# A change to a kernel

A Trainium2 kernel in raw Bass for eight cores. Each change is traced through the code before it is run; then its result is given, and at the end why.

## The inputs

From the reference program:

~~~python
kernel_name = 'mk_seq_preln_d1_jaxref_1024_4457af'
def setup_inputs(seed: int = 0):
    np.random.seed(seed)
    _w = jnp.asarray
    def _L0_attn_setup():
        import jax, jax.numpy as jnp
        import numpy as np
        from jax import lax
        DIM = 1024
        B, N = (4, 4096)
        def _rmsnorm(x, gamma):
            scale = jnp.asarray(x.shape[-1], x.dtype) ** 0.5
            norm = jnp.sqrt(jnp.sum(x * x, axis=-1, keepdims=True))
            return x / jnp.maximum(norm, 1e-12) * scale * gamma
        key = jax.random.key(seed)
        k1, k2 = jax.random.split(key)
        x = jax.random.normal(k1, (B, N, DIM), dtype=jnp.float32)
        w_qkva = jax.random.normal(k2, (3 * DIM, DIM), dtype=jnp.float32) * DIM ** (-0.5)
        gamma = jnp.ones((DIM,), dtype=jnp.float32)
        return {'x': x, 'w_qkva': w_qkva, 'gamma': gamma}
    _L0_attn_in = _L0_attn_setup()
    def _L0_ffn_setup():
        import jax, jax.numpy as jnp
        import numpy as np
        B, S, D, E, H = (4, 4096, 1024, 8, 128)
        key = jax.random.key(seed)
        ks = jax.random.split(key, 7)
        s_in = 1.0 / np.sqrt(D)
        s_h = 1.0 / np.sqrt(H)
        return {'x': jax.random.normal(ks[0], (B, S, D), dtype=jnp.float32), 'W1': jax.random.normal(ks[1], (E, D, H), dtype=jnp.float32) * s_in, 'b1': jax.random.normal(ks[2], (E, H), dtype=jnp.float32) * s_in, 'W2': jax.random.normal(ks[3], (E, H, D), dtype=jnp.float32) * s_h, 'b2': jax.random.normal(ks[4], (E, D), dtype=jnp.float32) * s_h, 'Wg': jax.random.normal(ks[5], (D, E), dtype=jnp.float32) * s_in, 'bg': jax.random.normal(ks[6], (E,), dtype=jnp.float32) * s_in}
    _L0_ffn_in = _L0_ffn_setup()
    _d = {
        "L0_attn_x": _L0_attn_in["x"],
        "L0_attn_w_qkva": _L0_attn_in["w_qkva"],
        "L0_attn_gamma": _L0_attn_in["gamma"],
        "L0_ffn_W1": _L0_ffn_in["W1"],
        "L0_ffn_b1": _L0_ffn_in["b1"],
        "L0_ffn_W2": _L0_ffn_in["W2"],
        "L0_ffn_b2": _L0_ffn_in["b2"],
        "L0_ffn_Wg": _L0_ffn_in["Wg"],
        "L0_ffn_bg": _L0_ffn_in["bg"],
    }
    _x0 = _d["L0_attn_x"]
    _d["L0_attn_x"] = jax.random.normal(jax.random.fold_in(jax.random.key(seed), 1), (8, 2048, 1024), dtype=_x0.dtype)
    del _x0
    return _d
~~~

## The kernel

This version passes the check below.

~~~python
import contextlib
import numpy as np
import concourse.bass as bass
import concourse.mybir as mybir
from concourse.bass_utils import run_bass_kernel_spmd
F32 = mybir.dt.float32
BF16 = mybir.dt.bfloat16
I32 = mybir.dt.int32
ALU = mybir.AluOpType
AF = mybir.ActivationFunctionType
AX = mybir.AxisListType
D = 1024
KC = 8
E = 8
H = 128
T = 2048
TC = 512
NCH = T // TC
NT = TC // 128
class Lane:
    def __init__(self, sem):
        self.sem = sem
        self.n = 0
        self.q = []
        self.met = {}
    def _waits(self, after):
        out = []
        for tok in after:
            if tok is None:
                continue
            sem, val = tok
            if self.met.get(sem, 0) < val:
                self.met[sem] = val
                out.append((sem, val))
        return out
    def do(self, fn, *after, tick=True):
        waits = self._waits(after)
        if tick:
            self.n += 1
        sem = self.sem
        def run(eng):
            for s, v in waits:
                eng.wait_ge(s, v)
            ins = fn(eng)
            if tick:
                ins.then_inc(sem, 1)
        self.q.append(run)
        return (sem, self.n)
    def dma(self, fn, chan, *after):
        waits = self._waits(after)
        chan.n += 16
        sem = chan.sem
        def run(eng):
            for s, v in waits:
                eng.wait_ge(s, v)
            fn(eng).then_inc(sem, 16)
        self.q.append(run)
        return (sem, chan.n)
    def wait(self, *after):
        waits = self._waits(after)
        def run(eng):
            for s, v in waits:
                eng.wait_ge(s, v)
        self.q.append(run)
class Chan:
    def __init__(self, sem):
        self.sem = sem
        self.n = 0
def build_program():
    nc = bass.Bass("TRN2", target_bir_lowering=False)
    din = lambda n, s: nc.dram_tensor(n, s, F32, kind="ExternalInput").ap()
    xd = din("xd", [NCH, 128, KC * TC])
    xt = din("xt", [NCH, 128, NT * D])
    wqd = din("wqd", [KC, 128, 3 * KC * 128])
    w1d = din("w1d", [128, E * KC * 128])
    w2d = din("w2d", [128, KC * E * 128])
    wgd = din("wgd", [128, KC * 128])
    b2d = din("b2d", [E, D])
    gamd = din("gamd", [128, KC])
    b1d = din("b1d", [32, E * H])
    nmd = din("nmd", [128, 1])
    bgd = din("bgd", [128, E])
    idd = din("idd", [128, 128])
    outd = nc.dram_tensor("outd", [NCH, 128, KC * TC], F32, kind="ExternalOutput").ap()
    gscr = nc.dram_tensor("gscr", [NCH, E, TC], BF16, kind="Internal").ap()
    stack = contextlib.ExitStack()
    with stack:
        sb = lambda n, s, dt: stack.enter_context(nc.sbuf_tensor(n, s, dt))
        wq = sb("wq", [128, KC, 3, KC, 128], BF16)
        w1 = sb("w1", [128, E, KC, 128], BF16)
        w2 = sb("w2", [128, KC, E, 128], BF16)
        wgx = sb("wgx", [128, KC, 128], BF16)
        w1b = sb("w1b", [128, E, 128], BF16)
        b2p = sb("b2p", [128, D], BF16)
        sele = sb("sele", [128, 128], BF16)
        selw = sb("selw", [128, 128], BF16)
        ones = sb("ones", [128, 128], BF16)
        ident = sb("ident", [128, 128], F32)
        identb = sb("identb", [128, 128], BF16)
        gam = sb("gam", [128, KC], F32)
        nm = sb("nm", [128, 1], F32)
        bgr = sb("bgr", [128, E], F32)
        wgs = sb("wgs", [128, E], F32)
        xb = [sb(f"xb{i}", [128, KC, TC], F32) for i in range(2)]
        xtok = sb("xtok", [128, NT, D], F32)
        xn = sb("xn", [128, NT, D], BF16)
        pb = [sb(f"pb{i}", [128, KC, TC], BF16) for i in range(3)]
        h1g = sb("h1g", [128, E, TC], BF16)
        grep = sb("grep", [128, E, TC], BF16)
        NSQ = 3
        sqr = [sb(f"sqr{i}", [128, TC], BF16) for i in range(NSQ)]
        asig = [sb(f"asig{i}", [128, TC], F32) for i in range(2)]
        NSC = 4
        sc = [sb(f"sc{i}", [128, TC], F32) for i in range(NSC)]
        rowsb = sb("rowsb", [128, TC], F32)
        gro = [sb(f"gro{i}", [128, TC], BF16) for i in range(2)]
        carry = sb("carry", [128, KC], F32)
        tm = sb("tm", [128, NT, 128], F32)
        tmi = sb("tmi", [128, NT, 10], F32)
        s8 = sb("s8", [128, NT, E], F32)
        u8 = sb("u8", [128, NT, E], F32)
        hi2 = sb("hi2", [128, NT, 2], BF16)
        vv = sb("vv", [128, NT], F32)
        aa = sb("aa", [128, NT], F32)
        bb = sb("bb", [128, NT], F32)
        rr = sb("rr", [128, NT], F32)
        r2 = sb("r2", [128, NT], F32)
        va = sb("va", [128, NT], F32)
        r1 = sb("r1", [128, NT], F32)
        nb1 = sb("nb1", [128, NT], F32)
        warm = sb("warm", [128, 2], F32)
        bst = sb("bst", [128, NT, 2, 6], F32)
        mv = sb("mv", [128, NT, 2], F32)
        h_of = [pb[0], pb[1], pb[1], pb[1]]
        xbf_of = [pb[2], pb[0], pb[2], pb[0]]
        ps = [stack.enter_context(nc.psum_tensor(f"ps{i}", [128, TC], F32)) for i in range(8)]
        NRING = 5
        psT = ps[7]
        psR = [ps[5], ps[6]]
        sem = lambda n: stack.enter_context(nc.semaphore(n))
        PE, ACT, DVE, POOL, SP = [Lane(sem(f"s_{n}")) for n in ("pe", "act", "dve", "pool", "sp")]
        chan = lambda n: Chan(sem(n))
        ms = {}
        ms["warm"] = DVE.do(lambda e: e.memset(warm[:], 1.0))
        ms["ones"] = POOL.do(lambda e: e.memset(ones[:], 1.0 / D))
        ms["se0"] = POOL.do(lambda e: e.memset(sele[:], 0.0))
        ms["sele"] = POOL.do(lambda e: e.memset(sele[:, 9:10], 1.0 / D), ms["se0"])
        ms["sw0"] = POOL.do(lambda e: e.memset(selw[:], 0.0))
        ms["selw"] = POOL.do(lambda e: e.memset(selw[:, 16:19], -1.0), ms["sw0"])
        ms["b2"] = POOL.do(lambda e: e.memset(b2p[:], 0.0))
        ms["tm"] = POOL.do(lambda e: e.memset(tm[:], 0.0))
        b1f = h1g[:].rearrange("p a b -> p (a b)").bitcast(F32)[:, 0:E * H]
        b1h = h1g[:, 4:6, :].rearrange("p a b -> p (a b)")
        ms["b1"] = POOL.do(lambda e: e.memset(b1f, 0.0))
        id_t = SP.dma(lambda e: e.dma_start(out=ident[:], in_=idd), chan("d_id"))
        xt_ch = [chan(f"d_xt{i}") for i in range(NT)]
        xt_t = {0: []}
        for i in range(NT):
            xt_t[0].append(SP.dma(lambda e, i=i: e.dma_start(
                out=xtok[:, i, :], in_=xt[0, :, i * D:(i + 1) * D]), xt_ch[i]))
        gam_t = SP.dma(lambda e: e.dma_start(out=gam[:], in_=gamd), chan("d_gam"))
        POOL.wait(xt_t[0][1])
        wq_t = [None] * KC
        def load_wq(j):
            if j == 0:
                wq_t[j] = [POOL.dma(lambda e, i=i: e.dma_start(
                    out=wq[:, 0, i], in_=wqd[0, :, i * 1024:(i + 1) * 1024]), chan(f"d_wq0{i}")) for i in range(3)]
            else:
                wq_t[j] = [POOL.dma(lambda e: e.dma_start(out=wq[:, j], in_=wqd[j]), chan(f"d_wq{j}"))] * 3
        load_wq(0)
        load_wq(1)
        wg_t = POOL.dma(lambda e: e.dma_start(out=wgx[:], in_=wgd), chan("d_wg"))
        for j in range(2, KC):
            load_wq(j)
        w1_t, w2_t = [], []
        for h in range(2):
            w1_t.append(POOL.dma(lambda e, h=h: e.dma_start(
                out=w1[:, 4 * h:4 * h + 4], in_=w1d[:, h * 4096:(h + 1) * 4096]), chan(f"d_w1{h}")))
        b2_t = POOL.dma(lambda e: e.dma_start(out=b2p[0:E, :], in_=b2d), chan("d_b2"), ms["b2"])
        for h in range(2):
            w2_t.append(POOL.dma(lambda e, h=h: e.dma_start(
                out=w2[:, 4 * h:4 * h + 4], in_=w2d[:, h * 4096:(h + 1) * 4096]), chan(f"d_w2{h}")))
        ring = {"i": 0}
        ring_free = [None] * NRING
        sc_i = {"i": 0}
        sc_free = [None] * NSC
        as_free = [None] * 2
        sq_i = {"i": 0}
        sq_free = [None] * NSQ
        psR_free = [None, None]
        gro_free = [[], []]
        xn_free = [None] * NT
        st = {"psT": None, "rowsb": None, "tm": ms["tm"], "grep": None, "h1g": None, "carry": [None] * KC}
        C = [dict(x2=[None] * KC, xbf=[None] * KC, h=[None] * KC, bn=[None] * NT, xn=[None] * NT,
                  h1g=[None] * E) for _ in range(NCH)]
        x_t = {c: [None] * KC for c in range(NCH)}
        def load_xd(c, q, *after):
            t = SP.dma(lambda e: e.dma_start(out=xb[c % 2][:, 2 * q:2 * q + 2, :],
                                             in_=xd[c, :, q * 1024:(q + 1) * 1024]), chan(f"d_xd{c}{q}"), *after)
            x_t[c][2 * q] = t
            x_t[c][2 * q + 1] = t
        def load_xt(c, i, *after):
            xt_t.setdefault(c, [None] * NT)[i] = SP.dma(lambda e: e.dma_start(
                out=xtok[:, i, :], in_=xt[c, :, i * D:(i + 1) * D]), xt_ch[i], C[c - 1]["xn"][i], *after)
        def ring_take():
            b = ring["i"] % NRING
            ring["i"] += 1
            return b
        def sc_take():
            b = sc_i["i"] % NSC
            sc_i["i"] += 1
            return b
        def newton(v, v_tok, out_ap, *out_after):
            t = DVE.do(lambda e: e.tensor_scalar(rr[:].bitcast(I32), v[:].bitcast(I32), 1, None,
                                                 ALU.arith_shift_right), v_tok)
            t = DVE.do(lambda e: e.tensor_scalar(rr[:].bitcast(I32), rr[:].bitcast(I32), -1.0, 1597463007.0,
                                                 ALU.mult, ALU.add), t)
            for it in range(3):
                t = DVE.do(lambda e: e.tensor_tensor(aa[:], rr[:], rr[:], ALU.mult), t)
                t = DVE.do(lambda e: e.scalar_tensor_tensor(bb[:], aa[:], -0.5, v[:], ALU.mult, ALU.mult), t)
                if it < 2:
                    t = DVE.do(lambda e: e.scalar_tensor_tensor(rr[:], bb[:], 1.5, rr[:], ALU.add, ALU.mult), t)
                else:
                    t = DVE.do(lambda e: e.scalar_tensor_tensor(out_ap, bb[:], 1.5, rr[:], ALU.add, ALU.mult),
                               t, *out_after)
                if it == 0:
                    yield t
            yield t
        def ln1_bn(c, i):
            for h in range(2):
                t = DVE.do(lambda e, h=h: e.bn_stats(bst[:, i, h, :], xtok[:, i, h * TC:(h + 1) * TC]), xt_t[c][i])
            C[c]["bn"][i] = DVE.do(lambda e: e.bn_aggr(mv[:, i, :], bst[:, i, :, :].rearrange("p a b -> p (a b)")), t)
        def ln1_small(c):
            t = DVE.do(lambda e: e.tensor_scalar_max(va[:], mv[:, :, 1], 9.765625e-33), C[c]["bn"][NT - 1])
            for t in newton(va, t, r1[:], C[c - 1]["xn"][NT - 1]):
                yield
            C[c]["r1"] = DVE.do(lambda e: e.scalar_tensor_tensor(nb1[:], mv[:, :, 0], -1.0, r1[:],
                                                                 ALU.mult, ALU.mult), t)
            yield
        def ln1_norm(c, i):
            C[c]["xn"][i] = ACT.do(lambda e: e.activation(xn[:, i, :], xtok[:, i, :], AF.Identity,
                                                          bias=nb1[:, i:i + 1], scale=r1[:, i:i + 1]),
                                   C[c]["r1"], xn_free[i])
        def ln1_turn(c, kp):
            b = ring_take()
            pbf = ps[b][:].bitcast(BF16)
            dst = h_of[c]
            for k in (2 * kp, 2 * kp + 1):
                for i in range(NT):
                    off = (k % 2) * TC + i * 128
                    t = PE.do(lambda e, k=k, i=i, off=off: e.matmul(
                        pbf[:, off:off + 128], xn[:, i, k * 128:(k + 1) * 128], identb[:],
                        start=True, stop=True, is_transpose=True),
                        C[c]["xn"][i], ms["identb"], ring_free[b] if (k % 2 == 0 and i == 0) else None,
                        tick=(k % 2 == 1 and i == NT - 1))
            for k in (2 * kp, 2 * kp + 1):
                ev = ACT.do(lambda e, k=k: e.activation(dst[:, k, :], pbf[:, (k % 2) * TC:(k % 2 + 1) * TC], AF.Copy,
                                                        scale=gam[:, k:k + 1]), t, gam_t,
                            C[c - 1].get("pe_q") if c >= 2 else None)
                C[c]["h"][k] = ev
            ring_free[b] = ev
            if kp == 3:
                for i in range(NT):
                    xn_free[i] = t
        def ln2_small(psT_tok):
            bc = lambda ap: ap.unsqueeze(2).broadcast_to([128, NT, E])
            t0 = DVE.do(lambda e: e.tensor_copy(tmi[:], psT[:].rearrange("p (t m) -> p t m", m=128)[:, :, 0:10]),
                        psT_tok)
            st["psT"] = t0
            t = DVE.do(lambda e: e.tensor_tensor(aa[:], tmi[:, :, 8], tmi[:, :, 8], ALU.mult), t0)
            t = DVE.do(lambda e: e.tensor_tensor(vv[:], tmi[:, :, 9], aa[:], ALU.subtract), t)
            t = DVE.do(lambda e: e.tensor_scalar(vv[:], vv[:], 0.0, 1e-5, ALU.max, ALU.add), t)
            u = DVE.do(lambda e: e.tensor_tensor(u8[:], wgs[:].unsqueeze(1).broadcast_to([128, NT, E]),
                                                 tmi[:, :, 8:9].broadcast_to([128, NT, E]), ALU.mult), wgs_tok)
            u = DVE.do(lambda e: e.tensor_tensor(s8[:], tmi[:, :, 0:8], u8[:], ALU.subtract), u)
            yield
            for r in newton(vv, t, r2[:]):
                yield
            t = DVE.do(lambda e: e.tensor_tensor(s8[:], s8[:], bc(r2[:]), ALU.mult), r, u)
            t = DVE.do(lambda e: e.tensor_tensor(s8[:], s8[:], bgr[:].unsqueeze(1).broadcast_to([128, NT, E]),
                                                 ALU.add), t, bg_t)
            t2 = DVE.do(lambda e: e.tensor_reduce(aa[:], s8[:], AX.X, ALU.max), t)
            t = DVE.do(lambda e: e.tensor_tensor(s8[:], s8[:], bc(aa[:]), ALU.subtract), t2)
            ex = ACT.do(lambda e: e.activation(u8[:], s8[:], AF.Exp), t)
            yield
            s = DVE.do(lambda e: e.tensor_tensor(vv[:], vv[:], r2[:], ALU.mult), r)
            h = DVE.do(lambda e: e.tensor_copy(hi2[:, :, 0], tmi[:, :, 8]))
            h2 = DVE.do(lambda e: e.tensor_copy(hi2[:, :, 1], vv[:]), s)
            for col, src in ((16, 0), (18, 0), (19, 1), (21, 1)):
                DVE.do(lambda e, col=col, src=src: e.tensor_copy(tm[:, :, col], hi2[:, :, src]), h2, st["tm"])
            DVE.do(lambda e: e.tensor_tensor(tm[:, :, 17], tmi[:, :, 8], hi2[:, :, 0], ALU.subtract), h2)
            DVE.do(lambda e: e.tensor_tensor(tm[:, :, 20], vv[:], hi2[:, :, 1], ALU.subtract), h2)
            yield
            s = DVE.do(lambda e: e.tensor_reduce(aa[:], u8[:], AX.X, ALU.add), ex)
            s = DVE.do(lambda e: e.reciprocal(bb[:], aa[:]), s)
            s = DVE.do(lambda e: e.tensor_tensor(tm[:, :, 0:8], u8[:], bc(bb[:]), ALU.mult), s, st["tm"])
            st["sm"] = DVE.do(lambda e: e.tensor_tensor(tm[:, :, 8:16], tm[:, :, 0:8], bc(r2[:]), ALU.mult), s)
            yield
        def cs_step(c, k):
            b = sq_i["i"] % NSQ
            sq_i["i"] += 1
            prior = {0: None, 1: C[0].get("pe_q"), 2: C[0].get("pe_h1"), 3: C[1].get("pe_h1")}[c]
            src = xb[c % 2][:, k, :]
            t1 = ACT.do(lambda e: e.activation(xbf_of[c][:, k, :], src, AF.Copy), C[c]["x2"][k], prior)
            t2 = ACT.do(lambda e: e.activation(sqr[b][:], src, AF.Square), C[c]["x2"][k], sq_free[b])
            C[c]["xbf"][k] = t1
            C[c].setdefault("cs", {})[k] = (b, t1, t2)
        def rows_step(c, k):
            bank = c % 2
            b, t1, t2 = C[c]["cs"][k]
            PE.do(lambda e: e.matmul(psR[bank][:], wgx[:, k, :], xbf_of[c][:, k, :], start=(k == 0), stop=False),
                  t1, psR_free[bank] if k == 0 else None, wg_t, tick=False)
            t = PE.do(lambda e: e.matmul(psR[bank][:], sele[:], sqr[b][:], start=False, stop=(k == KC - 1)),
                      t2, ms["sele"])
            sq_free[b] = t
            C[c]["rows"] = t
        def rows_out(c):
            t = ACT.do(lambda e: e.activation(rowsb[:], psR[c % 2][:], AF.Copy), C[c]["rows"], st["rowsb"])
            psR_free[c % 2] = t
            C[c]["rowsb"] = t
        def fwd_transposes(c):
            for i in range(NT):
                t = PE.do(lambda e, i=i: e.matmul(psT[:, i * 128:(i + 1) * 128], rowsb[:, i * 128:(i + 1) * 128],
                                                  ident[:], start=True, stop=True, is_transpose=True),
                          C[c]["rowsb"], st["psT"], id_t, tick=(i == NT - 1))
            st["rowsb"] = t
            C[c]["fwd"] = t
        bounce_ch = {n: chan(f"d_b{n}") for n in ("go", "gi")}
        def back(c):
            for i in range(NT):
                t = PE.do(lambda e, i=i: e.matmul(psT[:, i * 128:(i + 1) * 128], tm[:, i, :],
                                                  ident[:], start=True, stop=True, is_transpose=True),
                          st["psT"], st["sm"], id_t, tick=(i == NT - 1))
            st["tm"] = t
            gb = gro[c % 2]
            ta = ACT.do(lambda e: e.activation(gb[:], psT[:], AF.Copy), t, *gro_free[c % 2])
            st["psT"] = ta
            C[c]["gro"] = ta
            go = SP.dma(lambda e: e.dma_start(out=gscr[c], in_=gb[E:2 * E, :]), bounce_ch["go"], ta)
            C[c]["gi"] = SP.dma(lambda e: e.dma_start(out=grep[:], in_=gscr[c].partition_broadcast(128)),
                                bounce_ch["gi"], go, st["grep"])
            gro_free[c % 2] = [go]
        wt = ACT.do(lambda e: e.activation(warm[:, 1:2], warm[:, 0:1], AF.Sqrt), ms["warm"])
        ms["identb"] = ACT.do(lambda e: e.activation(identb[:], ident[:], AF.Copy), id_t)
        turn_bank = [psT, psR[0], psR[1], ps[4]]
        def head_stats(i):
            ln1_bn(0, i)
            t = DVE.do(lambda e: e.tensor_scalar_max(va[:, i:i + 1], mv[:, i, 1:2], 9.765625e-33), C[0]["bn"][i])
            C[0].setdefault("sd", {})[i] = ACT.do(lambda e: e.activation(vv[:, i:i + 1], va[:, i:i + 1], AF.Sqrt), t, wt)
        def head_norm(i):
            t = DVE.do(lambda e: e.reciprocal(r1[:, i:i + 1], vv[:, i:i + 1]), C[0]["sd"][i])
            C[0]["r1"] = DVE.do(lambda e: e.scalar_tensor_tensor(nb1[:, i:i + 1], mv[:, i, 0:1], -1.0, r1[:, i:i + 1],
                                                                 ALU.mult, ALU.mult), t)
            ln1_norm(0, i)
        def head_turn(i):
            pbf = turn_bank[i][:].bitcast(BF16)
            for k in range(KC):
                t = PE.do(lambda e, k=k: e.matmul(pbf[:, k * 128:(k + 1) * 128], xn[:, i, k * 128:(k + 1) * 128],
                                                  identb[:], start=True, stop=True, is_transpose=True),
                          C[0]["xn"][i], ms["identb"], tick=(k == KC - 1))
            xn_free[i] = t
            ev = DVE.do(lambda e: e.tensor_tensor(
                h_of[0][:, :, i * 128:(i + 1) * 128], pbf.rearrange("p (k t) -> p k t", t=128),
                gam[:].unsqueeze(2).broadcast_to([128, KC, 128]), ALU.mult), t, gam_t)
            return ev
        head_stats(0)
        head_stats(1)
        head_norm(0)
        head_stats(2)
        head_norm(1)
        e0 = head_turn(0)
        head_stats(3)
        head_norm(2)
        e1 = head_turn(1)
        head_norm(3)
        e2 = head_turn(2)
        e3 = head_turn(3)
        st["psT"], psR_free[0], psR_free[1], ring_free[4] = e0, e1, e2, e3
        C[0]["h"] = [e3] * KC
        load_xd(0, 0)
        load_xt(1, 0, wq_t[0][2])
        load_xt(1, 1, wq_t[1][0])
        load_xd(0, 1)
        load_xt(1, 2, wq_t[2][0])
        load_xd(0, 2)
        load_xt(1, 3, wq_t[3][0])
        load_xd(0, 3)
        bg_t = SP.dma(lambda e: e.dma_start(out=bgr[:], in_=bgd), chan("d_bg"))
        nm_t = SP.dma(lambda e: e.dma_start(out=nm[:], in_=nmd), chan("d_nm"))
        b1_t = SP.dma(lambda e: e.dma_start(out=b1f[0:32, :], in_=b1d), chan("d_b1"), ms["b1"])
        wgs_tok = None
        def gate_sums():
            for k in range(KC):
                t = PE.do(lambda e, k=k: e.matmul(psT[:, 0:E], ones[:], wgx[:, k, 0:E], start=(k == 0),
                                                  stop=(k == KC - 1)), wg_t, ms["ones"], st["psT"], tick=(k == KC - 1))
            t = DVE.do(lambda e: e.tensor_scalar_mul(wgs[:], psT[:, 0:E], float(D)), t)
            st["psT"] = t
            return t
        w1b_tok = [None, None]
        def w1_sums(h):
            b = ring_take()
            for k in range(KC):
                t = PE.do(lambda e, k=k: e.matmul(ps[b][:], selw[:], w1[:, 4 * h:4 * h + 4, k, :], start=(k == 0),
                                                  stop=(k == KC - 1)),
                          w1_t[h], ms["selw"], ring_free[b] if k == 0 else None, tick=(k == KC - 1))
            sl = slice(h * 512, (h + 1) * 512)
            t = DVE.do(lambda e: e.tensor_tensor(b1f[:, sl], ps[b][:], b1f[:, sl], ALU.add), t, b1_t)
            ring_free[b] = t
            t = DVE.do(lambda e: e.tensor_copy(b1h[:, sl], b1f[:, sl]), t)
            w1b_tok[h] = DVE.do(lambda e: e.scalar_tensor_tensor(
                w1b[:, 4 * h:4 * h + 4, :].rearrange("p a b -> p (a b)"), b1h[:, sl], nm[:, 0:1], b1f[:, sl],
                ALU.mult, ALU.add), t, nm_t)
            st["h1g"] = w1b_tok[h]
        def phase_a(c, hooks):
            h = C[c]["h"]
            hbc = h_of[c]
            xc = xb[c % 2]
            def hook(key):
                for fn in hooks.get(key, []):
                    fn()
            def group(j):
                banks = [ring_take() for _ in range(3)]
                ba, bk, bq = banks
                mm = [None] * 3
                def proj(i):
                    for k in range(KC):
                        mm[i] = PE.do(lambda e, k=k: e.matmul(
                            ps[banks[i]][:], wq[:, j, i, k, :], hbc[:, k, :], start=(k == 0),
                            stop=(k == KC - 1)), h[k] if j == 0 else None, wq_t[j][i],
                            ring_free[banks[i]] if k == 0 else None, tick=(k == KC - 1))
                proj(0)
                asl = j % 2
                sg = ACT.do(lambda e: e.activation(asig[asl][:], ps[ba][:], AF.Sigmoid), mm[0], as_free[asl])
                ring_free[ba] = sg
                hook((j, 0))
                proj(1)
                s = sc_take()
                init = 0.0 if c == 0 else carry[:, j:j + 1]
                sn = DVE.do(lambda e: e.tensor_tensor_scan(sc[s][:], asig[asl][:], ps[bk][:], init,
                                                           ALU.mult, ALU.add),
                            sg, mm[1], sc_free[s], st["carry"][j])
                as_free[asl] = sn
                ring_free[bk] = sn
                cy = DVE.do(lambda e: e.tensor_copy(carry[:, j:j + 1], sc[s][:, TC - 1:TC]), sn)
                st["carry"][j] = cy
                hook((j, 1))
                proj(2)
                at = DVE.do(lambda e: e.tensor_tensor(sc[s][:], ps[bq][:], sc[s][:], ALU.mult), mm[2], cy)
                ring_free[bq] = at
                x2 = POOL.do(lambda e: e.tensor_tensor(xc[:, j, :], xc[:, j, :], sc[s][:], ALU.add),
                             at, x_t[c][j])
                sc_free[s] = x2
                C[c]["x2"][j] = x2
                if j == KC - 1:
                    C[c]["pe_q"] = mm[2]
                hook((j, 2))
            for j in range(KC):
                group(j)
        def phase_f(c, hooks):
            def hook(key):
                for fn in hooks.get(key, []):
                    fn()
            xc = xb[c % 2]
            gb = gro[c % 2]
            def expert(e_):
                b = ring_take()
                for k in range(KC):
                    PE.do(lambda e, k=k: e.matmul(ps[b][:], w1[:, e_, k, :], xbf_of[c][:, k, :],
                                                  start=(k == 0), stop=False),
                          C[c]["xbf"][k] if e_ == 0 else None, w1_t[e_ // 4],
                          ring_free[b] if k == 0 else None, tick=False)
                t = PE.do(lambda e: e.matmul(ps[b][:], w1b[:, e_, :], gb[:], start=False, stop=True),
                          C[c]["gro"], w1b_tok[e_ // 4])
                mt = DVE.do(lambda e: e.scalar_tensor_tensor(h1g[:, e_, :], ps[b][:], 0.0, grep[:, e_, :],
                                                             ALU.max, ALU.mult), t, C[c]["gi"], st["h1g"])
                ring_free[b] = mt
                C[c]["h1g"][e_] = mt
                C[c]["pe_h1"] = t
                if e_ == E - 1:
                    st["grep"] = mt
                hook(("h", e_))
            sts = [chan(f"d_st{c}{q}") for q in range(4)]
            step = 2 if c < NCH - 1 else 1
            C[c]["st"] = {}
            def outtile(d):
                b = ring_take()
                PE.do(lambda e: e.matmul(ps[b][:], b2p[:, d * 128:(d + 1) * 128], gb[:], start=True, stop=False),
                      C[c]["gro"], b2_t, ring_free[b], tick=False)
                for e_ in range(E):
                    t = PE.do(lambda e, e_=e_: e.matmul(ps[b][:], w2[:, d, e_, :], h1g[:, e_, :],
                                                        start=False, stop=(e_ == E - 1)),
                              C[c]["h1g"][e_], w2_t[d // 4], tick=(e_ == E - 1))
                o = DVE.do(lambda e: e.tensor_tensor(xc[:, d, :], ps[b][:], xc[:, d, :], ALU.add), t,
                           C[c]["cs"][d][1], C[c]["cs"][d][2])
                ring_free[b] = o
                if d % step == step - 1:
                    lo = d - step + 1
                    C[c]["st"][d // 2] = SP.dma(lambda e: e.dma_start(
                        out=outd[c, :, lo * TC:(d + 1) * TC], in_=xc[:, lo:d + 1, :]), sts[d // 2], o)
                if d == KC - 1:
                    st["h1g"] = t
                    gro_free[c % 2].append(t)
                if d % 2 == 1 and d > 2 and c + 2 < NCH:
                    load_xd(c + 2, d // 2 - 1, C[c]["st"][d // 2 - 1])
                hook(("y", d))
            for e_ in range(E):
                expert(e_)
            for d in range(KC):
                outtile(d)
            if c + 2 < NCH:
                load_xd(c + 2, 3, C[c]["st"][3])
        def add(hooks, key, fn):
            hooks.setdefault(key, []).append(fn)
        def slices(hooks, gen_fn, keys):
            box = {}
            def first():
                box["g"] = gen_fn()
                next(box["g"])
            add(hooks, keys[0], first)
            for key in keys[1:]:
                add(hooks, key, lambda: next(box["g"], None))
            add(hooks, keys[-1], lambda: [None for _ in box["g"]])
        def stat_hooks(hooks, c):
            for k in range(KC - 1):
                add(hooks, (k + 1, 2), lambda k=k: cs_step(c, k))
                add(hooks, (k + 1, 2), lambda k=k: rows_step(c, k))
        def ln2_hooks(hooks, c, p):
            add(hooks, p[0], lambda: cs_step(c, KC - 1))
            add(hooks, p[1], lambda: rows_step(c, KC - 1))
            add(hooks, p[1], lambda: rows_out(c))
            add(hooks, p[2], lambda: fwd_transposes(c))
            slices(hooks, lambda: ln2_small(C[c]["fwd"]), p[3:9])
            add(hooks, p[9], lambda: back(c))
        A_PLACES = [(0, 2), (1, 0), (1, 1), (1, 1), (1, 2), (2, 1), (2, 2), (3, 2), (4, 1), (5, 0)]
        F_PLACES = [("h", 0), ("h", 1), ("h", 2), ("h", 2), ("h", 3), ("h", 4), ("h", 5), ("h", 7), ("y", 0), ("y", 1)]
        hk = {}
        stat_hooks(hk, 0)
        add(hk, (1, 2), lambda: gate.update(t=gate_sums()))
        gate = {}
        for n, i in ((2, 0), (3, 1), (4, 2), (5, 3)):
            add(hk, (n, 2), lambda i=i: ln1_bn(1, i))
        slices(hk, lambda: ln1_small(1), [(5, 2), (5, 2), (6, 1)])
        for p, i in (((6, 1), 0), ((6, 1), 1), ((6, 2), 2), ((6, 2), 3)):
            add(hk, p, lambda i=i: ln1_norm(1, i))
        for kp, p in enumerate([(7, 0), (7, 1), (7, 1), (7, 2)]):
            add(hk, p, lambda kp=kp: ln1_turn(1, kp))
        phase_a(0, hk)
        wgs_tok = gate["t"]
        for i in range(NT):
            load_xd(1, i, wq_t[6 + i // 2][0])
        for i in range(NT):
            load_xt(2, i)
        hk = {}
        ln2_hooks(hk, 0, A_PLACES)
        stat_hooks(hk, 1)
        for n, i in ((5, 0), (6, 1), (6, 2), (7, 3)):
            add(hk, (n, 1), lambda i=i: ln1_bn(2, i))
        add(hk, (6, 0), lambda: w1_sums(0))
        add(hk, (7, 0), lambda: w1_sums(1))
        phase_a(1, hk)
        def norm_hooks(hooks, c):
            slices(hooks, lambda: ln1_small(c), [("h", 0), ("h", 1), ("h", 2)])
            for n in range(NT):
                add(hooks, ("h", n + 3), lambda n=n: ln1_norm(c, n))
            for kp in range(4):
                add(hooks, ("y", kp + 1), lambda kp=kp: ln1_turn(c, kp))
        hk = {}
        norm_hooks(hk, 2)
        phase_f(0, hk)
        for i in range(NT):
            load_xt(3, i)
        hk = {}
        ln2_hooks(hk, 1, A_PLACES)
        stat_hooks(hk, 2)
        for n, i in ((4, 0), (5, 1), (6, 2), (7, 3)):
            add(hk, (n, 1), lambda i=i: ln1_bn(3, i))
        phase_a(2, hk)
        hk = {}
        norm_hooks(hk, 3)
        phase_f(1, hk)
        hk = {}
        ln2_hooks(hk, 2, A_PLACES)
        stat_hooks(hk, 3)
        phase_a(3, hk)
        hk = {}
        ln2_hooks(hk, 3, F_PLACES)
        phase_f(2, hk)
        phase_f(3, {})
        SP.wait(*[t for c in range(NCH) for t in C[c]["st"].values()])
        block = stack.enter_context(nc.Block())
        def put(lane):
            def body(eng):
                for fn in lane.q:
                    fn(eng)
            return body
        block.sync(put(SP))
        block.gpsimd(put(POOL))
        block.scalar(put(ACT))
        block.vector(put(DVE))
        block.tensor(put(PE))
    return nc
_NC = {}
def _get_nc():
    if "nc" not in _NC:
        _NC["nc"] = build_program()
    return _NC["nc"]
def kernel(L0_attn_x, L0_attn_w_qkva, L0_attn_gamma, L0_ffn_W1, L0_ffn_b1,
           L0_ffn_W2, L0_ffn_b2, L0_ffn_Wg, L0_ffn_bg):
    x = np.asarray(L0_attn_x, dtype=np.float32)
    nb = x.shape[0]
    wq = np.asarray(L0_attn_w_qkva, dtype=np.float32)
    wqr = wq.reshape(3, KC, 128, KC, 128)[[2, 1, 0]].transpose(1, 4, 0, 3, 2)
    w1 = np.asarray(L0_ffn_W1, dtype=np.float32).reshape(E, KC, 128, H).transpose(2, 0, 1, 3)
    w2 = np.asarray(L0_ffn_W2, dtype=np.float32).reshape(E, H, KC, 128).transpose(1, 2, 0, 3)
    wg = np.zeros((128, KC, 128), dtype=np.float32)
    wg[:, :, 0:E] = np.asarray(L0_ffn_Wg, dtype=np.float32).reshape(KC, 128, E).transpose(1, 0, 2)
    wg[:, :, E] = 1.0 / D
    b1r = np.zeros((32, E * H), dtype=np.float32)
    b1r[19:22] = np.asarray(L0_ffn_b1, dtype=np.float32).reshape(1, E * H)
    nmd = np.zeros((128, 1), dtype=np.float32)
    nmd[18] = -1.0
    nmd[21] = -1.0
    shared = {
        "wqd": np.ascontiguousarray(wqr).reshape(KC, 128, 3 * KC * 128),
        "w1d": np.ascontiguousarray(w1).reshape(128, E * KC * 128),
        "w2d": np.ascontiguousarray(w2).reshape(128, KC * E * 128),
        "wgd": wg.reshape(128, KC * 128),
        "b2d": np.ascontiguousarray(np.asarray(L0_ffn_b2, dtype=np.float32)),
        "gamd": np.ascontiguousarray(np.asarray(L0_attn_gamma, dtype=np.float32).reshape(KC, 128).T),
        "b1d": b1r,
        "nmd": nmd,
        "bgd": np.ascontiguousarray(np.broadcast_to(np.asarray(L0_ffn_bg, dtype=np.float32), (128, E))),
        "idd": np.eye(128, dtype=np.float32),
    }
    in_maps = []
    for b in range(nb):
        m = dict(shared)
        xc = x[b].reshape(NCH, TC, KC, 128)
        m["xd"] = np.ascontiguousarray(xc.transpose(0, 3, 2, 1)).reshape(NCH, 128, KC * TC)
        xq = x[b].reshape(NCH, NT, 128, D)
        m["xt"] = np.ascontiguousarray(xq.transpose(0, 2, 1, 3)).reshape(NCH, 128, NT * D)
        in_maps.append(m)
    res = run_bass_kernel_spmd(_get_nc(), in_maps, core_ids=list(range(nb)))
    out = np.empty((nb, T, D), dtype=np.float32)
    for b in range(nb):
        o = res.results[b]["outd"].reshape(NCH, 128, KC, TC)
        out[b] = o.transpose(0, 3, 2, 1).reshape(T, D)
    return out
~~~

## The check

Each version is built for the chip and then run in the instruction-level simulator with its race detector on. The run must end, and the outputs must be finite and agree with the reference within bounds. A version can fail by a data race, a semaphore race, a deadlock, NaN or inf, wrong values, a read of memory that it has not written, or a refusal by the build. The simulator fills memory that was never written with NaN and refuses most reads of bytes that still belong to an earlier tile.

## Change 1, to the kernel above

~~~diff
--- before.py
+++ after.py
@@ -74,7 +74,7 @@
     wqd = din("wqd", [KC, 128, 3 * KC * 128])
     w1d = din("w1d", [128, E * KC * 128])
     w2d = din("w2d", [128, KC * E * 128])
-    wgd = din("wgd", [128, KC * 128])
+    wgd = din("wgd", [128, KC * 16])
     b2d = din("b2d", [E, D])
     gamd = din("gamd", [128, KC])
     b1d = din("b1d", [32, E * H])
@@ -98,6 +98,7 @@
         ident = sb("ident", [128, 128], F32)
         identb = sb("identb", [128, 128], BF16)
         gam = sb("gam", [128, KC], F32)
+        wgf = sb("wgf", [128, KC, 16], F32)
         nm = sb("nm", [128, 1], F32)
         bgr = sb("bgr", [128, E], F32)
         wgs = sb("wgs", [128, E], F32)
@@ -152,34 +153,19 @@
         b1f = h1g[:].rearrange("p a b -> p (a b)").bitcast(F32)[:, 0:E * H]
         b1h = h1g[:, 4:6, :].rearrange("p a b -> p (a b)")
         ms["b1"] = POOL.do(lambda e: e.memset(b1f, 0.0))
-        id_t = SP.dma(lambda e: e.dma_start(out=ident[:], in_=idd), chan("d_id"))
+        ms["wgx"] = POOL.do(lambda e: e.memset(wgx[:], 0.0))
+        ms["junk"] = DVE.do(lambda e: e.memset(grep[:, 0, :], 0.0))
         xt_ch = [chan(f"d_xt{i}") for i in range(NT)]
         xt_t = {0: []}
         for i in range(NT):
             xt_t[0].append(SP.dma(lambda e, i=i: e.dma_start(
                 out=xtok[:, i, :], in_=xt[0, :, i * D:(i + 1) * D]), xt_ch[i]))
+        id_t = SP.dma(lambda e: e.dma_start(out=ident[:], in_=idd), chan("d_id"))
         gam_t = SP.dma(lambda e: e.dma_start(out=gam[:], in_=gamd), chan("d_gam"))
-        POOL.wait(xt_t[0][1])
-        wq_t = [None] * KC
-        def load_wq(j):
-            if j == 0:
-                wq_t[j] = [POOL.dma(lambda e, i=i: e.dma_start(
-                    out=wq[:, 0, i], in_=wqd[0, :, i * 1024:(i + 1) * 1024]), chan(f"d_wq0{i}")) for i in range(3)]
-            else:
-                wq_t[j] = [POOL.dma(lambda e: e.dma_start(out=wq[:, j], in_=wqd[j]), chan(f"d_wq{j}"))] * 3
-        load_wq(0)
-        load_wq(1)
-        wg_t = POOL.dma(lambda e: e.dma_start(out=wgx[:], in_=wgd), chan("d_wg"))
-        for j in range(2, KC):
-            load_wq(j)
-        w1_t, w2_t = [], []
-        for h in range(2):
-            w1_t.append(POOL.dma(lambda e, h=h: e.dma_start(
-                out=w1[:, 4 * h:4 * h + 4], in_=w1d[:, h * 4096:(h + 1) * 4096]), chan(f"d_w1{h}")))
-        b2_t = POOL.dma(lambda e: e.dma_start(out=b2p[0:E, :], in_=b2d), chan("d_b2"), ms["b2"])
-        for h in range(2):
-            w2_t.append(POOL.dma(lambda e, h=h: e.dma_start(
-                out=w2[:, 4 * h:4 * h + 4], in_=w2d[:, h * 4096:(h + 1) * 4096]), chan(f"d_w2{h}")))
+        wgf_t = SP.dma(lambda e: e.dma_start(out=wgf[:].rearrange("p a b -> p (a b)"), in_=wgd), chan("d_wg"))
+        bg_t = SP.dma(lambda e: e.dma_start(out=bgr[:], in_=bgd), chan("d_bg"))
+        nm_t = SP.dma(lambda e: e.dma_start(out=nm[:], in_=nmd), chan("d_nm"))
+        b1_t = SP.dma(lambda e: e.dma_start(out=b1f[0:32, :], in_=b1d), chan("d_b1"), ms["b1"])
         ring = {"i": 0}
         ring_free = [None] * NRING
         sc_i = {"i": 0}
@@ -194,14 +180,15 @@
         C = [dict(x2=[None] * KC, xbf=[None] * KC, h=[None] * KC, bn=[None] * NT, xn=[None] * NT,
                   h1g=[None] * E) for _ in range(NCH)]
         x_t = {c: [None] * KC for c in range(NCH)}
-        def load_xd(c, q, *after):
-            t = SP.dma(lambda e: e.dma_start(out=xb[c % 2][:, 2 * q:2 * q + 2, :],
+        def load_xd(c, q, *after, lane=None):
+            t = (lane or SP).dma(lambda e: e.dma_start(out=xb[c % 2][:, 2 * q:2 * q + 2, :],
                                              in_=xd[c, :, q * 1024:(q + 1) * 1024]), chan(f"d_xd{c}{q}"), *after)
             x_t[c][2 * q] = t
             x_t[c][2 * q + 1] = t
-        def load_xt(c, i, *after):
-            xt_t.setdefault(c, [None] * NT)[i] = SP.dma(lambda e: e.dma_start(
-                out=xtok[:, i, :], in_=xt[c, :, i * D:(i + 1) * D]), xt_ch[i], C[c - 1]["xn"][i], *after)
+        def load_xt(c, i, *after, lane=None):
+            xt_t.setdefault(c, [None] * NT)[i] = (lane or SP).dma(lambda e: e.dma_start(
+                out=xtok[:, i, :], in_=xt[c, :, i * D:(i + 1) * D]),
+                xt_ch[i] if lane is None else chan(f"d_xtp{i}"), C[c - 1]["xn"][i], *after)
         def ring_take():
             b = ring["i"] % NRING
             ring["i"] += 1
@@ -281,8 +268,8 @@
                                                  ALU.add), t, bg_t)
             t2 = DVE.do(lambda e: e.tensor_reduce(aa[:], s8[:], AX.X, ALU.max), t)
             t = DVE.do(lambda e: e.tensor_tensor(s8[:], s8[:], bc(aa[:]), ALU.subtract), t2)
+            yield
             ex = ACT.do(lambda e: e.activation(u8[:], s8[:], AF.Exp), t)
-            yield
             s = DVE.do(lambda e: e.tensor_tensor(vv[:], vv[:], r2[:], ALU.mult), r)
             h = DVE.do(lambda e: e.tensor_copy(hi2[:, :, 0], tmi[:, :, 8]))
             h2 = DVE.do(lambda e: e.tensor_copy(hi2[:, :, 1], vv[:]), s)
@@ -343,6 +330,10 @@
         wt = ACT.do(lambda e: e.activation(warm[:, 1:2], warm[:, 0:1], AF.Sqrt), ms["warm"])
         ms["identb"] = ACT.do(lambda e: e.activation(identb[:], ident[:], AF.Copy), id_t)
         turn_bank = [psT, psR[0], psR[1], ps[4]]
+        def idle_mm(n):
+            for _ in range(n):
+                PE.do(lambda e: e.matmul(ps[3][:], grep[:, 0, 0:128], grep[:, 0, :], start=True, stop=True),
+                      ms["junk"], tick=False)
         def head_stats(i):
             ln1_bn(0, i)
             t = DVE.do(lambda e: e.tensor_scalar_max(va[:, i:i + 1], mv[:, i, 1:2], 9.765625e-33), C[0]["bn"][i])
@@ -353,41 +344,81 @@
                                                                  ALU.mult, ALU.mult), t)
             ln1_norm(0, i)
         def head_turn(i):
-            pbf = turn_bank[i][:].bitcast(BF16)
             for k in range(KC):
-                t = PE.do(lambda e, k=k: e.matmul(pbf[:, k * 128:(k + 1) * 128], xn[:, i, k * 128:(k + 1) * 128],
-                                                  identb[:], start=True, stop=True, is_transpose=True),
-                          C[0]["xn"][i], ms["identb"], tick=(k == KC - 1))
+                off = (k % 4 // 2) * TC + i * 128
+                t = PE.do(lambda e, k=k, off=off: e.matmul(
+                    turn_bank[k // 4 * 2 + k % 2][:].bitcast(BF16)[:, off:off + 128], xn[:, i, k * 128:(k + 1) * 128],
+                    identb[:], start=True, stop=True, is_transpose=True),
+                    C[0]["xn"][i], ms["identb"], tick=(i == NT - 1 or k == KC - 1))
+                if i == NT - 1:
+                    C[0].setdefault("turn", {})[k] = t
             xn_free[i] = t
-            ev = DVE.do(lambda e: e.tensor_tensor(
-                h_of[0][:, :, i * 128:(i + 1) * 128], pbf.rearrange("p (k t) -> p k t", t=128),
-                gam[:].unsqueeze(2).broadcast_to([128, KC, 128]), ALU.mult), t, gam_t)
-            return ev
+        idle_mm(28)
         head_stats(0)
         head_stats(1)
         head_norm(0)
+        head_turn(0)
+        idle_mm(3)
         head_stats(2)
         head_norm(1)
-        e0 = head_turn(0)
+        head_turn(1)
+        idle_mm(3)
         head_stats(3)
         head_norm(2)
-        e1 = head_turn(1)
+        head_turn(2)
+        idle_mm(3)
         head_norm(3)
-        e2 = head_turn(2)
-        e3 = head_turn(3)
-        st["psT"], psR_free[0], psR_free[1], ring_free[4] = e0, e1, e2, e3
-        C[0]["h"] = [e3] * KC
-        load_xd(0, 0)
-        load_xt(1, 0, wq_t[0][2])
-        load_xt(1, 1, wq_t[1][0])
-        load_xd(0, 1)
-        load_xt(1, 2, wq_t[2][0])
-        load_xd(0, 2)
-        load_xt(1, 3, wq_t[3][0])
-        load_xd(0, 3)
-        bg_t = SP.dma(lambda e: e.dma_start(out=bgr[:], in_=bgd), chan("d_bg"))
-        nm_t = SP.dma(lambda e: e.dma_start(out=nm[:], in_=nmd), chan("d_nm"))
-        b1_t = SP.dma(lambda e: e.dma_start(out=b1f[0:32, :], in_=b1d), chan("d_b1"), ms["b1"])
+        head_turn(3)
+        for k in range(KC):
+            off = (k % 4 // 2) * TC
+            src = turn_bank[k // 4 * 2 + k % 2][:].bitcast(BF16)[:, off:off + TC]
+            if k % 2 == 0:
+                C[0]["h"][k] = DVE.do(lambda e, k=k, src=src: e.tensor_scalar_mul(h_of[0][:, k, :], src, gam[:, k:k + 1]),
+                                      C[0]["turn"][k], gam_t)
+            else:
+                C[0]["h"][k] = ACT.do(lambda e, k=k, src=src: e.activation(h_of[0][:, k, :], src, AF.Copy,
+                                                                           scale=gam[:, k:k + 1]),
+                                      C[0]["turn"][k], gam_t)
+        st["psT"], psR_free[0], psR_free[1], ring_free[4] = [C[0]["h"][k] for k in (2, 3, 6, 7)]
+        POOL.wait(xt_t[0][1])
+        wq_t = [None] * KC
+        def load_wq(j):
+            if j == 0:
+                wq_t[j] = [POOL.dma(lambda e, i=i: e.dma_start(
+                    out=wq[:, 0, i], in_=wqd[0, :, i * 1024:(i + 1) * 1024]), chan(f"d_wq0{i}")) for i in range(3)]
+            else:
+                wq_t[j] = [POOL.dma(lambda e: e.dma_start(out=wq[:, j], in_=wqd[j]), chan(f"d_wq{j}"))] * 3
+        load_wq(0)
+        load_xd(0, 0, lane=POOL)
+        load_wq(1)
+        load_wq(2)
+        wg_t = POOL.do(lambda e: e.tensor_copy(wgx[:, :, 0:16], wgf[:]), wgf_t, ms["wgx"])
+        load_xt(1, 0, lane=POOL)
+        load_xd(0, 1, lane=POOL)
+        load_xt(1, 1, lane=POOL)
+        load_wq(3)
+        load_xt(1, 2, lane=POOL)
+        load_wq(4)
+        load_xt(1, 3, lane=POOL)
+        load_xd(0, 2, lane=POOL)
+        load_wq(5)
+        load_wq(6)
+        load_xd(0, 3, lane=POOL)
+        load_wq(7)
+        load_xd(1, 0, lane=POOL)
+        load_xd(1, 1, lane=POOL)
+        w1_t, w2_t = [], []
+        def load_w1(h):
+            w1_t.append(POOL.dma(lambda e: e.dma_start(
+                out=w1[:, 4 * h:4 * h + 4], in_=w1d[:, h * 4096:(h + 1) * 4096]), chan(f"d_w1{h}")))
+        load_w1(0)
+        load_xd(1, 2, lane=POOL)
+        load_w1(1)
+        load_xd(1, 3, lane=POOL)
+        b2_t = POOL.dma(lambda e: e.dma_start(out=b2p[0:E, :], in_=b2d), chan("d_b2"), ms["b2"])
+        for h in range(2):
+            w2_t.append(POOL.dma(lambda e, h=h: e.dma_start(
+                out=w2[:, 4 * h:4 * h + 4], in_=w2d[:, h * 4096:(h + 1) * 4096]), chan(f"d_w2{h}")))
         wgs_tok = None
         def gate_sums():
             for k in range(KC):
@@ -523,7 +554,7 @@
         def stat_hooks(hooks, c):
             for k in range(KC - 1):
                 add(hooks, (k + 1, 2), lambda k=k: cs_step(c, k))
-                add(hooks, (k + 1, 2), lambda k=k: rows_step(c, k))
+                add(hooks, (k + 2, 0) if k < KC - 2 else (k + 1, 2), lambda k=k: rows_step(c, k))
         def ln2_hooks(hooks, c, p):
             add(hooks, p[0], lambda: cs_step(c, KC - 1))
             add(hooks, p[1], lambda: rows_step(c, KC - 1))
@@ -531,39 +562,37 @@
             add(hooks, p[2], lambda: fwd_transposes(c))
             slices(hooks, lambda: ln2_small(C[c]["fwd"]), p[3:9])
             add(hooks, p[9], lambda: back(c))
-        A_PLACES = [(0, 2), (1, 0), (1, 1), (1, 1), (1, 2), (2, 1), (2, 2), (3, 2), (4, 1), (5, 0)]
-        F_PLACES = [("h", 0), ("h", 1), ("h", 2), ("h", 2), ("h", 3), ("h", 4), ("h", 5), ("h", 7), ("y", 0), ("y", 1)]
+        A_PLACES = [(0, 2), (1, 0), (1, 2), (1, 2), (2, 2), (3, 2), (4, 0), (4, 2), (5, 0), (5, 2)]
+        F_PLACES = [("h", 0), ("h", 1), ("h", 2), ("h", 2), ("h", 3), ("h", 4), ("h", 6), ("h", 7), ("y", 0), ("y", 1)]
         hk = {}
         stat_hooks(hk, 0)
-        add(hk, (1, 2), lambda: gate.update(t=gate_sums()))
         gate = {}
-        for n, i in ((2, 0), (3, 1), (4, 2), (5, 3)):
-            add(hk, (n, 2), lambda i=i: ln1_bn(1, i))
-        slices(hk, lambda: ln1_small(1), [(5, 2), (5, 2), (6, 1)])
+        for n in range(NT):
+            add(hk, (n + 1, 2), lambda n=n: ln1_bn(1, n))
+        slices(hk, lambda: ln1_small(1), [(5, 2), (5, 2), (6, 0)])
         for p, i in (((6, 1), 0), ((6, 1), 1), ((6, 2), 2), ((6, 2), 3)):
             add(hk, p, lambda i=i: ln1_norm(1, i))
-        for kp, p in enumerate([(7, 0), (7, 1), (7, 1), (7, 2)]):
+        add(hk, (6, 0), lambda: gate.update(t=gate_sums()))
+        for kp, p in enumerate([(7, 0), (7, 1), (7, 2), (7, 2)]):
             add(hk, p, lambda kp=kp: ln1_turn(1, kp))
         phase_a(0, hk)
         wgs_tok = gate["t"]
-        for i in range(NT):
-            load_xd(1, i, wq_t[6 + i // 2][0])
         for i in range(NT):
             load_xt(2, i)
         hk = {}
         ln2_hooks(hk, 0, A_PLACES)
         stat_hooks(hk, 1)
-        for n, i in ((5, 0), (6, 1), (6, 2), (7, 3)):
-            add(hk, (n, 1), lambda i=i: ln1_bn(2, i))
-        add(hk, (6, 0), lambda: w1_sums(0))
-        add(hk, (7, 0), lambda: w1_sums(1))
+        add(hk, (6, 2), lambda: w1_sums(0))
+        add(hk, (7, 2), lambda: w1_sums(1))
         phase_a(1, hk)
         def norm_hooks(hooks, c):
-            slices(hooks, lambda: ln1_small(c), [("h", 0), ("h", 1), ("h", 2)])
             for n in range(NT):
-                add(hooks, ("h", n + 3), lambda n=n: ln1_norm(c, n))
+                add(hooks, ("h", n), lambda n=n: ln1_bn(c, n))
+            slices(hooks, lambda: ln1_small(c), [("h", 4), ("h", 5), ("h", 6)])
+            for n in range(NT):
+                add(hooks, ("h", 7) if n < 2 else ("y", 0), lambda n=n: ln1_norm(c, n))
             for kp in range(4):
-                add(hooks, ("y", kp + 1), lambda kp=kp: ln1_turn(c, kp))
+                add(hooks, ("y", kp + 3), lambda kp=kp: ln1_turn(c, kp))
         hk = {}
         norm_hooks(hk, 2)
         phase_f(0, hk)
@@ -572,8 +601,6 @@
         hk = {}
         ln2_hooks(hk, 1, A_PLACES)
         stat_hooks(hk, 2)
-        for n, i in ((4, 0), (5, 1), (6, 2), (7, 3)):
-            add(hk, (n, 1), lambda i=i: ln1_bn(3, i))
         phase_a(2, hk)
         hk = {}
         norm_hooks(hk, 3)
@@ -612,7 +639,7 @@
     wqr = wq.reshape(3, KC, 128, KC, 128)[[2, 1, 0]].transpose(1, 4, 0, 3, 2)
     w1 = np.asarray(L0_ffn_W1, dtype=np.float32).reshape(E, KC, 128, H).transpose(2, 0, 1, 3)
     w2 = np.asarray(L0_ffn_W2, dtype=np.float32).reshape(E, H, KC, 128).transpose(1, 2, 0, 3)
-    wg = np.zeros((128, KC, 128), dtype=np.float32)
+    wg = np.zeros((128, KC, 16), dtype=np.float32)
     wg[:, :, 0:E] = np.asarray(L0_ffn_Wg, dtype=np.float32).reshape(KC, 128, E).transpose(1, 0, 2)
     wg[:, :, E] = 1.0 / D
     b1r = np.zeros((32, E * H), dtype=np.float32)
@@ -624,7 +651,7 @@
         "wqd": np.ascontiguousarray(wqr).reshape(KC, 128, 3 * KC * 128),
         "w1d": np.ascontiguousarray(w1).reshape(128, E * KC * 128),
         "w2d": np.ascontiguousarray(w2).reshape(128, KC * E * 128),
-        "wgd": wg.reshape(128, KC * 128),
+        "wgd": wg.reshape(128, KC * 16),
         "b2d": np.ascontiguousarray(np.asarray(L0_ffn_b2, dtype=np.float32)),
         "gamd": np.ascontiguousarray(np.asarray(L0_attn_gamma, dtype=np.float32).reshape(KC, 128).T),
         "b1d": b1r,
~~~

### Trace

1. Hunks in order.
- `wgd` shrinks to [128, 128] fp32; new SBUF `wgf` [128, 8, 16] fp32.
- New memsets: `wgx` (POOL), `grep[:, 0, :]` (DVE, token `ms["junk"]`). Small loads move to the SP head; weight loads leave.
- `load_xd` and `load_xt` get `lane`; POOL `load_xt` uses new semaphores `d_xtp{i}`.
- `ln2_small`: a `yield` moves ahead of the Exp.
- `idle_mm` writes `ps[3]` and reads `grep[:, 0, :]`.
- `head_turn` spreads k over four banks; evacuation is per k, DVE for even k, ACT for odd k.
- Weight and x loads sit on POOL; `wg_t` becomes a POOL copy.
- Hooks move: `rows_step`, `A_PLACES`, `F_PLACES`, `gate_sums`, `ln1_bn`, `w1_sums`, `norm_hooks`.
- Host `wg` has 16 columns.

2. New head layout. The bank index is `k // 4 * 2 + k % 2` and `off = (k % 4 // 2) * TC + i * 128`.
- k=0: `psT`, off i·128. k=1: `psR[0]`, off i·128.
- k=2: `psT`, off 512+i·128. k=3: `psR[0]`, off 512+i·128.
- k=4 and 6: `psR[1]`. k=5 and 7: `ps[4]`.
A bank seen as bf16 has 1024 columns. The last block ends at 512+384+128 = 1024, so it fits. Runs start on even offsets and have length 128.

3. PE counts in the head. `idle_mm` has `tick=False`. `head_turn(0..2)` tick only at k=7, which gives PE values 1, 2, 3. `head_turn(3)` ticks at every k, so `C[0]["turn"][k] = (s_pe, 4+k)`, from 4 up to 11.

4. Is a bank read while PE still writes it? The k=0 evacuation is `tensor_scalar_mul(h_of[0][:, 0, :], src, ...)` on DVE. It reads `psT` columns 0..511 on all 128 partitions and waits on `C[0]["turn"][0]` = PE≥4 and on `gam_t`.
- PE's value-6 instruction is the k=2, i=3 transpose, which writes `psT` columns 896..1023.
- Its waits are `C[0]["xn"][3]` and `ms["identb"]`. `met` already holds both from k=0, so no wait is emitted.
- DVE does not wait for PE≥6 before the read, and PE does not wait for DVE before the write. PE issues k=1 and k=2 directly after k=0, at the moment DVE is released.
The Trainium skill, PSUM — Partial Sum Buffer, states that a TensorE write and a VectorE read on one bank and quadrant collide even at disjoint columns, and that guards must go by bank rather than by address. The pair is unordered in the same bank.

5. The other three banks, same question.
- k=1: ACT reads `psR[0]` after PE≥5; k=3 writes that bank at value 7. Unordered.
- k=4: DVE reads `psR[1]` after PE≥8; k=6 writes it at value 10. DVE's earlier waits are 4, 6 and 8, none of them 10.
- k=5: ACT reads `ps[4]` after PE≥9; k=7 writes it at value 11. Unordered as well.
- k=2, 3, 6, 7 wait on the last write of their bank. DVE and ACT never share a bank, since even k goes to DVE and odd k to ACT.
The removed code waited on the tick at `k == KC - 1` of a bank that only that tile wrote. That whole-bank guard left with the block.

6. Could an earlier wait cover step 4? DVE's instructions just before the k=0 read are from `head_norm(3)`, and they wait on ACT's `sd[3]` only. ACT's `xn[3]` precedes the transposes of tile 3. No path carries PE≥6 to DVE.

7. Bank release. `st["psT"], psR_free[0], psR_free[1], ring_free[4]` take `h[2], h[3], h[6], h[7]`. Each is the later reader of its bank on the same in-order queue as the earlier reader. The first `proj` matmuls wait `h[k] if j == 0`, and the writers of `pb[0][:, k, :]` are exactly those tokens.

8. `idle_mm`. Operands are bf16 [128,128] and [128,512] in SBUF, and the output fills one fp32 bank. `grep[:, 0, :]` is written by the memset before the read through `ms["junk"]`. The first ring use of `ps[3]` is group 1, bank `ba`, with `start=(k == 0)`. The Trainium skill, PSUM — Partial Sum Buffer, states that matmuls complete in program order. The later DMA into `grep` waits `go`, then `ta`, then the PE tick in `back(0)`, which follows all idle matmuls.

9. `wgx`. The POOL memset writes all of it. The copy into columns 0:16 waits `wgf_t` and `ms["wgx"]`. Columns 0..7 hold Wg, column 8 holds 1/D, the rest is zero. `rows_step` and `gate_sums` wait `wg_t`. Both operands are in SBUF, which is legal for GpSimd.

10. Deadlock on the POOL queue? `load_xt(1, i, lane=POOL)` waits `C[0]["xn"][i]`, which depends only on SP loads, DVE and ACT. The wq loads wait on nothing from compute. The POOL adds `x2` come after all DMA issues. `load_xd(1, q)` fills `xb[1]`, which has no earlier user. No cycle forms.

11. Semaphore counts. `xt_ch[i]` reaches 16 for chunk 0, 32 for chunk 2 and 48 for chunk 3; chunk 1 uses `d_xtp{i}` at 16. `load_xt(2, i)` waits `C[1]["xn"][i]`, which comes after `bn[3]` of chunk 1 and hence after chunk 0's load. Two DMAs are never in flight on one of these channels.

12. `sqr` ring, three slots, in `phase_a(1)`.
- Chunk 0 used indices 0..6. `cs(0,7)` at (0,2) takes slot 1, and `rows(0,7)` follows at (1,0).
- `cs(1,0)` at (1,2) takes slot 2, with its `rows` at (2,0).
- `cs(1,6)` at (7,2) comes after `rows(1,5)` at (7,0).
At most two slots are pending, so `sq_free[b]` is always the token of the last reader.

13. Slices. `ln2_small` still has six yields over six keys. The Exp now opens slice 4 and waits `t`, which follows `u`, the last reader of `u8`. `back` at (5,2) comes after the drain at (5,0). In `phase_f(2)` the drain is at ("y",0) and `back(3)` at ("y",1).

14. `gate_sums` at (6,0) waits `st["psT"]` = `h[2]`, and `fwd_transposes(0)` waits its DVE token. `w1_sums` at (6,2) and (7,2) come before `phase_f(0)` reads `w1b_tok`.

15. `norm_hooks`. `ln1_bn(c, n)` at h0..h3 overwrites `mv` and `bst`. It waits `xt_t[c][n]`, which follows `xn[c-1][n]` and hence the `nb1` write that last read `mv`. `newton` drains at h6 and waits `C[c - 1]["xn"][3]` before it writes `r1`. The norms wait `xn_free[i]`. The turns at y3..y6 wait `pe_q` of the previous chunk before they overwrite `pb[1]`.

16. Weighing. Steps 7 to 15 close. Steps 4 and 5 leave four unordered pairs of a PE write and a DVE or ACT read in one PSUM bank. They are absent from no schedule, since no semaphore orders them, and they fall in the head, before any other changed code runs. The bytes are disjoint, so a detector that compares addresses only would let them through, which leaves some room for a pass. The forecast is a PSUM bank conflict, first at the k=0 read of `psT` against the k=2 transpose.

Verdict before the run: it fails with a data race (chance of passing: 22 in 100).

### Result

The version failed with a data race.

~~~text
PsumBankConflict: PSUM bank conflict (core 0): DVE READ(ps7) and the earlier PE WRITE(ps7) both use PSUM bank 7, partitions 0-31, and nothing orders them: the earlier instruction is PE instruction #64 and engine DVE is only synchronized with PE instructions through #62.
Prior Instruction I-1503 :  PE Matmult out=[dt.bfloat16@ps7_set+896:[[1024, 128], [1, 128]]] in=[dt.bfloat16@identb_set:[[128, 128], [1, 128]], dt.bfloat16@xn_set+3328:[[4096, 128], [1, 128]]] start_tensor_calc=True stop_tensor_calc=True is_transpose=True tile_size=(128, 128) tile_position=(0, 0)  update:S[s_pe]++1
Current Instruction I-622 : DVE TensorScalarPtr out=[dt.bfloat16@pb0_set:[[4096, 128], [1, 512]]] in=[dt.bfloat16@ps7_set:[[1024, 128], [1, 512]], dt.float32@gam_set:[[8, 128], [1, 1]]] op0=AluOpType.mult reverse0=False op1=AluOpType.bypass reverse1=False apply_transpose=False is_tensor_scalar_addr=False is_scalar_tensor_tensor=False is_tensor_tensor_scan=False negate_second_output=False  update:S[s_dve]++1
~~~

## Trying a fix

Steps 4 and 5 found this. In the message, DVE's `pb0` write reading `ps7` is the k=0 evacuation; PE #64, at column 896, is the k=2, i=3 transpose. DVE is synchronized through #62, the k=0 transpose. Each read must wait for its bank's last write.

~~~diff
--- before.py
+++ after.py
@@ -375,9 +375,9 @@
             if k % 2 == 0:
                 C[0]["h"][k] = DVE.do(lambda e, k=k, src=src: e.tensor_scalar_mul(h_of[0][:, k, :], src, gam[:, k:k + 1]),
-                                      C[0]["turn"][k], gam_t)
+                                      C[0]["turn"][k | 2], gam_t)
             else:
                 C[0]["h"][k] = ACT.do(lambda e, k=k, src=src: e.activation(h_of[0][:, k, :], src, AF.Copy,
                                                                            scale=gam[:, k:k + 1]),
-                                      C[0]["turn"][k], gam_t)
+                                      C[0]["turn"][k | 2], gam_t)
         st["psT"], psR_free[0], psR_free[1], ring_free[4] = [C[0]["h"][k] for k in (2, 3, 6, 7)]
         POOL.wait(xt_t[0][1])
~~~

`k | 2` maps 0, 1, 4 and 5 to 2, 3, 6 and 7, so DVE waits for PE 6 and 10 and ACT for 7 and 11, the last writes of their banks. PE reaches 11 without waiting for an evacuation, so no deadlock arises, and no count or space changes. The remaining risk is a fault in the moved hooks or loads that the head conflict hid; their waits appear closed. Chance of passing: 87 in 100.

The patched version passed the check.

The run confirms that waiting on `C[0]["turn"][k | 2]` removes the reported conflict and that no second fault shows in the simulator. The patched version was not run on a chip. The patch cures the fault. It gives up the overlap of the k=0, 1, 4 and 5 evacuations with the transposes that follow theirs, up to and including the last one into their bank. "Each read must wait for its bank's last write" is stricter than the rule: a later transpose that waits for the read would order the pair too. The four-bank layout stays. The moved loads and hooks passed together; none was tested alone.

## Why change 1 failed

The rule comes from the Trainium skill, PSUM — Partial Sum Buffer: two engines on one bank and quadrant must be ordered, even at disjoint columns. The earlier kernel gave each tile its own bank and read it after the tick at `k == KC - 1`, so one wait covered the bank. A run on a chip could also go wrong: that page reports `PSUM_COLLISION` and wrong read data when such accesses overlap; this kernel on a chip is not run.

The trace in hindsight. Step 4 decided it, and the reported pair is the one it forecast. Step 16 is false in one clause: the pairs do not fall before any other changed code runs, since the `grep` memset and the `idle_mm` matmuls come ahead of them on DVE and PE; the forecast does not rest on it. In step 6, "only" leaves out a wait on DVE's own semaphore: the `nb1` write waits for the reciprocal before it, which carries no PE count either. In step 13, "slice 4" is right only with the slices counted from zero; counted from one, the Exp opens the fifth. The three further pairs of step 5 were not reported (not run alone); the patched version does not have them, since `k | 2` covers them. The message settles the doubt in step 16: the detector compares banks, so disjoint bytes are not let through. The lines of steps 8 to 15 stand unchanged in the patched version, and so does the bank release of step 7, which supports them for the simulator only. No step rested on left-out lines.

To carry over. For each PSUM bank that a change touches, check that any two accesses by different engines among TensorE, VectorE and ScalarE that share a quadrant of the bank are ordered, whichever columns they use. Where several matmul or transpose outputs share a bank and a quadrant, each read must come after the writes issued before it there, and each later write must either come before the read too or wait for it.
